# A change to a kernel

A Trainium2 kernel in raw Bass. Each change is traced through the code before it is run; then its result is given, and at the end why.

## The inputs

From the reference program:

~~~python
kernel_name = 'mk_conv_preact_d1_conv_nchw256_20b66c'
_drawn_inputs = setup_inputs
def setup_inputs(seed: int = 0):
    np.random.seed(seed)
    _w = jnp.asarray
    def _rec_inputs():
        import jax
        import jax.numpy as jnp
        _gk = jax.random.key(seed)
        x = -2.928e-05 + 0.1 * jax.random.normal(jax.random.fold_in(_gk, 1), (4, 256, 64, 64), jnp.float32)
        return x
    x = _rec_inputs()
    def _L0_conv_setup():
        import jax, jax.numpy as jnp
        import numpy as np
        B, C, H, W = (4, 256, 64, 64)
        CI = C // 2
        EPS = 1e-05
        key = jax.random.key(seed)
        ks = jax.random.split(key, 3)
        return {'x': jax.random.normal(ks[0], (B, C, H, W), dtype=jnp.float32) * 0.1, 'g_w': jax.random.normal(ks[1], (CI, C), dtype=jnp.float32) * 0.05, 'g_b': jnp.zeros((CI,), dtype=jnp.float32), 'W_w': jax.random.normal(ks[2], (C, CI), dtype=jnp.float32) * 0.05, 'W_b': jnp.zeros((C,), dtype=jnp.float32), 'gamma': jnp.ones((C,), dtype=jnp.float32), 'beta': jnp.zeros((C,), dtype=jnp.float32)}
    _L0_conv_all = _L0_conv_setup()
    _L0_conv_in = {k: v for k, v in _L0_conv_all.items() if k in ('g_w', 'g_b', 'W_w', 'W_b', 'gamma', 'beta', )}
    del _L0_conv_all
    return {
        "x": x,
        "L0_conv_g_w": _L0_conv_in["g_w"],
        "L0_conv_g_b": _L0_conv_in["g_b"],
        "L0_conv_W_w": _L0_conv_in["W_w"],
        "L0_conv_W_b": _L0_conv_in["W_b"],
        "L0_conv_gamma": _L0_conv_in["gamma"],
        "L0_conv_beta": _L0_conv_in["beta"],
    }
def setup_inputs(seed=0):
    import zlib
    import numpy as np
    out = dict(_drawn_inputs(seed))
    spreads = {'L0_conv_g_b': (0.0, 0.1),
     'L0_conv_W_b': (0.0, 0.1),
     'L0_conv_gamma': (1.0, 0.2),
     'L0_conv_beta': (0.0, 0.1)}
    factors = {}
    for name, (base, spread) in spreads.items():
        noise = np.random.default_rng([zlib.crc32(name.encode()), seed]).standard_normal(out[name].shape)
        drawn = base * np.exp(spread * noise) if base else spread * noise
        out[name] = jnp.asarray(drawn.astype(out[name].dtype))
    for name, factor in factors.items():
        out[name] = (out[name] * factor).astype(out[name].dtype)
    return out
~~~

## The kernel

This version passes the check below. Parts that the changes do not touch are left out, as marked.

~~~python
from contextlib import ExitStack
import concourse.bass as bass
from concourse import mybir
F32 = mybir.dt.float32
F32R = mybir.dt.float32r
ALU = mybir.AluOpType
ACT = mybir.ActivationFunctionType
AX = mybir.AxisListType
P = 128
B, C, N = 4, 256, 4096
CI = 128
K = C // P
W = 512
NB = N // W
T = W // P
TPB = NB * T
TILES = NB * TPB
X_CUTS = 2
GROUP = 8
GN_EPS, BN_EPS = 1e-5, 1e-5
SLOTS = 8
LBUFS = 5
HIS, LOS = 3, 2
LAG = 2
HEAD = 12
def pair(i, j):
    return i * NB - i * (i + 1) // 2 + (j - i - 1)
PAIRS = NB * (NB - 1) // 2
CHUNKS = [(j, c) for j in range(NB) for c in range(j, NB)]
CHUNK_NO = {jc: u for u, jc in enumerate(CHUNKS)}
SLOT = [0, 1, 2, 3, 4, 5, 6, 7,
        0, 1, 2, 3, 4, 5, 6,
        7, 0, 1, 2, 3, 4,
        5, 6, 7, 0, 1,
        2, 3, 4, 5,
        6, 7, 1,
        3, 2,
        3]
BEFORE = {u: max((v for v in range(u) if SLOT[v] == SLOT[u]), default=None) for u in range(len(CHUNKS))}
PRODUCTS = [(j, c, t) for j, c in CHUNKS for t in range(T)]
PRODUCT_NO = {jct: s for s, jct in enumerate(PRODUCTS)}
NPROD = len(PRODUCTS)
NLEFT = PAIRS * T
def plan_tiles(j):
    nr, nl = T * (NB - j), T * j
    end = 1 if j < NB - 1 else 0.12
    right = [(end * q / (nr - 1), j + q // T, q % T) for q in range(nr)]
    left = [(0.05 + 0.85 * (q + 0.5) / nl, q // T, q % T) for q in range(nl)]
    return [(c, r) for _, c, r in sorted(right + left)]
ORDER = [plan_tiles(j) for j in range(NB)]
def tile(p):
    j, i = divmod(p, TPB)
    c, r = ORDER[j][i]
    return j, c, r, c < j
LEFT = [p for p in range(TILES) if tile(p)[3]]
RIGHT = [p for p in range(TILES) if not tile(p)[3]]
LEFT_NO = {p: w for w, p in enumerate(LEFT)}
RIGHT_NO = {p: n for n, p in enumerate(RIGHT)}
LEFT_OF = {j: [w for w, p in enumerate(LEFT) if p // TPB == j] for j in range(1, NB)}
PE_SUMS = (NB - 2, NB - 1)
ADDED = [w for w, p in enumerate(LEFT) if p // TPB not in PE_SUMS]
NADD = len(ADDED)
HI_BUF = [p % HIS for p in range(TILES - 1)] + [1]
HI_BEFORE = [max(q for q in range(p - 2 * HIS, p) if HI_BUF[q % TILES] == HI_BUF[p]) for p in range(TILES)]
ADDS_AT = [[w for w in ADDED if min(LEFT[w] + 1, (LEFT[w] // TPB + 1) * TPB - 1) == p] for p in range(TILES)]
IN_PSUM = [p for p in range(TILES) if not tile(p)[3] or p // TPB in PE_SUMS]
PSUM_NO = {p: n for n, p in enumerate(IN_PSUM)}
def last_use(u):
    j, c = CHUNKS[u]
    return j * TPB + ORDER[j].index((c, T - 1))
def plan_products():
    at = {}
    for j in range(1, NB):
        n = T * (NB - j)
        steps = range((j - 1) * TPB, (j - 1) * TPB + 25)
        where = [s for s in steps if not tile(s)[3]]
        more = [s for s in steps if tile(s)[3]]
        lack = n - len(where)
        if lack > 0:
            where = sorted(where + [more[q * len(more) // lack] if more else steps[-1] for q in range(lack)])
        for q in range(n):
            c, t = j + q // T, q % T
            u = CHUNK_NO[j, c]
            step = where[q * len(where) // n]
            if BEFORE[u] is not None:
                step = max(step, last_use(BEFORE[u]) + 1 + (t // 2 if j == 1 else t))
            at[j, c, t] = min(step, j * TPB - 1)
    return at
PRODUCT_STEP = plan_products()
PRODUCTS_AT = [[x for x in PRODUCTS if PRODUCT_STEP.get(x) == s] for s in range(TILES)]
TAKE_STEP = {x: max(s, min(s + 1, x[0] * TPB - 3)) for x, s in PRODUCT_STEP.items()}
TAKES_AT = [[x for x in PRODUCTS if TAKE_STEP.get(x) == s] for s in range(TILES)]
COLS_STEP = {j: max(TAKE_STEP[x] for x in PRODUCTS if x[0] == j) for j in range(1, NB)}
ROWS_STEP = {j: min(COLS_STEP[j] + 1, j * TPB - 1) for j in range(1, NB)}
FIRST_EXP = -5
def plan_exps():
    at = {}
    for j, c in CHUNKS:
        merged = COLS_STEP[j] + 2 if j else 0
        for t in range(T):
            step = j * TPB + ORDER[j].index((c, 0)) - 7 + t
            at[j, c, t] = max(step, min(merged, j * TPB - LAG - 1)) if j else max(step, FIRST_EXP)
    return at
EXP_STEP = plan_exps()
assert all(s < j * TPB - LAG for j, s in COLS_STEP.items())
EXPS_AT = {s: [x for x in PRODUCTS if EXP_STEP[x] == s] for s in range(FIRST_EXP, TILES)}
EXP_NO = {x: n for n, x in enumerate(x for s in range(FIRST_EXP, TILES) for x in EXPS_AT[s])}
LAST_EXP = {j: max(EXP_NO[x] for x in EXP_NO if x[0] == j) for j in range(NB)}
SPILLS = {k: [u for u, (j, c) in enumerate(CHUNKS) if c > j and SLOT[u] == k] for k in range(SLOTS)}
LAST_IN_SLOT = {k: max(u for u in range(len(CHUNKS)) if SLOT[u] == k) for k in range(SLOTS)}
X_AT = (NB - 2) * TPB
STATS_AT = X_AT + 10
GROUP_AT = STATS_AT + NB
XN_AT = GROUP_AT + 4
NEXT_AT = XN_AT + 4
NEXT_PRODUCTS = {NEXT_AT + q: x for q, x in enumerate(PRODUCTS[:T * NB])}
assert max(NEXT_PRODUCTS) + 1 < TILES + FIRST_EXP
SPARE_FROM, SPARE_TO = last_use(LAST_IN_SLOT[0]) + 1, NEXT_AT
def plan_buffers():
    free = [0] * LBUFS + [SPARE_FROM] * T
    held = [None] * (LBUFS + T)
    buf, before, step = [], [], []
    for w, p in enumerate(LEFT):
        spare = p - 9 >= SPARE_FROM and p < SPARE_TO
        k = min(range(LBUFS + (T if spare else 0)), key=lambda k: (free[k], k))
        buf.append(k)
        before.append(held[k])
        step.append(max(p - 9, free[k]))
        held[k] = w
        free[k] = p + (-1 if w >= NADD else 2)
    return buf, before, step
LEFT_BUF, LEFT_BEFORE, LOAD_STEP = plan_buffers()
LOADS = {k: [w for w in range(NLEFT) if LEFT_BUF[w] == k] for k in range(LBUFS + T)}
SLOT_USE = [last_use(LAST_IN_SLOT[k]) for k in range(SLOTS)]
SLOT_USE[0] = max(LEFT[w] for w in range(NLEFT) if LEFT_BUF[w] >= LBUFS)
assert all(EXP_STEP[tile(LEFT[w])[1], tile(LEFT[w])[0], 0] < LEFT[LEFT_BEFORE[w]] - LAG
           for w in range(NLEFT) if LEFT_BEFORE[w] is not None)
SPILLS_AT = {}
for _u, (_j, _c) in enumerate(CHUNKS):
    if _c > _j:
        SPILLS_AT.setdefault(TAKE_STEP.get((_j, _c, T - 1), -1), []).append(_u)
INVERT_AT, TAKE_AT, SCALE_AT, WY_AT = 0, 1, 2, (5, 9)
G_AT = {T * (c - 1) - 1: c for c in range(2, NB)}
NEXT_G_AT = {TILES - 16 + 4 * c: c for c in range(2)}
assert all(s > p for s, c in NEXT_G_AT.items() for p in range(TILES) if tile(p)[1] <= c)
MAXROW_AT = {min(max(ROWS_STEP[j] + 2, LEFT[LEFT_OF[j - 1][-1]] - 1 if j > 1 else 0), LEFT[LEFT_OF[j][0]] - LAG - 1): j
             for j in range(1, NB)}
AHEAD = {s: min(w for w, p in enumerate(LEFT) if p > s + 6) for s in range(GROUP_AT + 2, max(NEXT_G_AT) + 1)}
FQ = 4
FW = N // FQ
PIECES = [(b, q) for b in range(B) for q in range(FQ)]
FIN_AT = {X_AT + 2 + 3 * q: (True, 2, q) for q in range(FQ)}
LAST_PRODUCT = max(max(PRODUCT_STEP.values()), SLOT_USE[0], SLOT_USE[1])
FIN_ORDER = [(True, q // FQ, q % FQ) for q in range(2 * FQ)] + [(False, q // FQ, q % FQ) for q in range(2 * FQ)]
FIN_AT |= {LAST_PRODUCT + 2 + 5 * n // 2: piece for n, piece in enumerate(FIN_ORDER)}
assert min(s for s, piece in FIN_AT.items() if piece[:2] == (False, 1)) > max(SLOT_USE[2], SLOT_USE[3]) + 1
assert max(FIN_AT) < TILES
def plan_shared(more):
    order = []
# ... lines 160 to 175 left out
SHARED = {more: plan_shared(more) for more in (False, True)}
LAST_HEAD_G = max(c for s, c in G_AT.items() if s < HEAD)
def nonlocal_block(nc, x, wg, bg, ww, vec, out):
    spill = nc.dram_tensor("spill", [PAIRS, P, T, W], F32, kind="Internal").ap()
    yd = nc.dram_tensor("yd", [B, CI, N], F32, kind="Internal").ap()
    xd = x.rearrange("b (k p) n -> b p k n", p=P)
    outd = out.rearrange("b (k p) n -> b p k n", p=P)
    with ExitStack() as ctx:
        def sb(name, shape, dt=F32):
            return ctx.enter_context(nc.sbuf_tensor(name, shape, dt))
        def psum(name, shape):
            return ctx.enter_context(nc.psum_tensor(name, shape, F32))
        def sem(name):
            return ctx.enter_context(nc.semaphore(name))
        with ExitStack() as scope:
            def scoped(name, shape):
                return scope.enter_context(nc.sbuf_tensor(name, shape, F32R))
# ... lines 193 to 200 left out
        ring = sb("ring", [P, SLOTS, T, W])
# ... lines 202 to 232 left out
        rsum = sb("rsum", [P, 2, T, NB])
        lsum = sb("lsum", [P, T])
# ... lines 235 to 252 left out
        gn_own = sem("gn_own")
# ... lines 254 to 273 left out
        loaded = [sem(f"loaded{k}") for k in range(LBUFS + T)]
        left_sub = sem("left_sub")
        left_exp = sem("left_exp")
        right_exp = sem("right_exp")
# ... lines 278 to 282 left out
        right_summed = sem("right_summed")
# ... lines 284 to 292 left out
        wy_counted = sem("wy_counted")
        bn_own = sem("bn_own")
        bn_var = sem("bn_var")
        bn_rstd = sem("bn_rstd")
        bn_ready = sem("bn_ready")
        fin_x = [sem(f"fin_x{b}") for b in range(B - 1)]
        fin_x_last = [sem(f"fin_x_last{q}") for q in range(FQ)]
        fin_y = [sem(f"fin_y{b}") for b in range(B)]
        fin_wy = sem("fin_wy")
        fin_scaled = sem("fin_scaled")
        fin_added = sem("fin_added")
        fin_out_first = [sem(f"fin_out_first{q}") for q in range(FQ)]
        fin_out = sem("fin_out")
        block = ctx.enter_context(nc.Block())
        def spill_count(n, u):
            mine = SPILLS[SLOT[u]]
            return n * (16 * len(mine)) + 16 * (mine.index(u) + 1)
        def left_at(w):
            k = LEFT_BUF[w]
            return lbuf[:, k, :] if k < LBUFS else ring[:, 0, k - LBUFS, :]
        def whole(p):
            return pps[:, PSUM_NO[p] % 2, :] if p in PSUM_NO else left_at(LEFT_NO[p])
        @block.sync
        def _(sp):
            def load_x(n, q):
                k, cut = divmod(q, X_CUTS)
                cols = slice(cut * (N // X_CUTS), (cut + 1) * (N // X_CUTS))
                sp.dma_start(xraw[:, k, cols], xd[bass.ds(n, 1), :, k, cols].rearrange("b p n -> p (b n)")
                             ).then_inc(x_in[q], 16)
            def send(n, u):
                sp.wait_ge(f_taken, n * NPROD + PRODUCT_NO[(*CHUNKS[u], T - 1)] + 1)
                sp.dma_start(spill[pair(*CHUNKS[u])], ring[:, SLOT[u], :, :]).then_inc(spilled[SLOT[u]], 16)
            def load_left(b, w):
                j, i, r, _ = tile(LEFT[w])
                v = LEFT_BEFORE[w]
                if v is None and LEFT_BUF[w] < LBUFS:
                    sp.wait_ge(spilled[SLOT[CHUNK_NO[i, j]]], spill_count(b, CHUNK_NO[i, j]))
                elif v is None:
                    sp.wait_ge(tile_used, b * TILES + SPARE_FROM)
                elif v < NADD:
                    sp.wait_ge(left_added, b * NADD + v + 1)
                else:
                    sp.wait_ge(left_exp, b * NLEFT + v + 1)
                sp.dma_start(left_at(w), spill[pair(i, j), :, r, :]).then_inc(loaded[LEFT_BUF[w]], 16)
            def store_y(b, j):
                sp.wait_ge(y_made, b * NB + j + 1)
                sp.dma_start(yd[bass.ds(b, 1), :, j * W:(j + 1) * W].rearrange("b p w -> p (b w)"), yn[:, :]
                             ).then_inc(y_stored, 16)
            def load_final(is_x, b, q):
                cols = slice(q * FW, (q + 1) * FW)
                if is_x:
                    sp.dma_start(fx[b][:, :, cols], xd[b, :, :, cols]
                                 ).then_inc(fin_x[b] if b < B - 1 else fin_x_last[q], 16)
                else:
                    sp.dma_start(fy[b][:, cols], yd[b, :, cols]).then_inc(fin_y[b], 16)
            def step(b, s, more, tail=False):
                if more and s == X_AT:
                    sp.wait_ge(tile_used, b * TILES + max(SLOT_USE[k] for k in range(SLOTS // 2, SLOTS)) + 1)
                    for q in range(K * X_CUTS):
                        load_x(b + 1, q)
# ... lines 353 to 365 left out
                if not more and s in FIN_AT:
                    is_x, n, q = FIN_AT[s]
                    if q == 0:
                        use = {(True, 2): SLOT_USE[4:8], (False, 0): SLOT_USE[0:2], (False, 1): SLOT_USE[2:4]}
                        if (is_x, n) in use:
                            sp.wait_ge(tile_used, b * TILES + max(use[is_x, n]) + 1)
                        if is_x and n == 0:
                            sp.wait_ge(f_made, B * NPROD)
                        if not is_x and n == 0:
                            sp.wait_ge(y_stored, (B - 1) * (16 * NB))
# ... lines 376 to 400 left out
            for f, (b, q) in enumerate(PIECES):
                cols = slice(q * FW, (q + 1) * FW)
                sp.wait_ge(fin_added, f + 1)
                sp.dma_start(outd[b, :, :, cols], fx[b][:, :, cols]
                             ).then_inc(fin_out if b > 0 else fin_out_first[q], 16)
                if b == 1:
                    sp.wait_ge(fin_out_first[q], 16)
# ... lines 408 to 410 left out
        def _(pool):
            def rstd(n):
                pool.wait_ge(gn_var, n + 1)
                nc.gpsimd.tensor_tensor(gst[:, 3, :], gst[:, 2, :], neghalf[:, :], ALU.pow).then_inc(gn_rstd, 1)
            def make_xl(n, c):
                cols = slice(c * W, (c + 1) * W)
                pool.wait_ge(xh_made, n * NB + c + 1)
                nc.gpsimd.tensor_tensor(xl[:, :, cols], xraw[:, :, cols], xh[:, :, cols].bitcast(F32),
                                        ALU.subtract).then_inc(xl_made, 1)
            def make_gl(b, c):
                pool.wait_ge(gh_made, b * NB + c + 1)
                nc.gpsimd.tensor_tensor(gl[:, c, :, :], lacc[:, :].rearrange("p (t c) -> p t c", t=T),
                                        gh[:, c, :, :].bitcast(F32), ALU.subtract).then_inc(gl_made, 1)
            def image(b, more):
                for c in range(len(NEXT_G_AT), NB):
                    make_gl(b, c)
                for w in range(NLEFT):
                    if more and w == AHEAD[GROUP_AT + 2]:
                        rstd(b + 1)
                    for c in range(NB):
                        if more and w == AHEAD[XN_AT + c]:
                            make_xl(b + 1, c)
                    for s, c in NEXT_G_AT.items():
                        if more and w == AHEAD[s]:
                            make_gl(b + 1, c)
                    j = tile(LEFT[w])[0]
                    if w == LEFT_OF[j][0]:
                        pool.wait_ge(maxrow_made, b * (NB - 1) + j)
                    mine = LOADS[LEFT_BUF[w]]
                    pool.wait_ge(loaded[LEFT_BUF[w]], b * (16 * len(mine)) + 16 * (mine.index(w) + 1))
                    nc.gpsimd.tensor_tensor(left_at(w), left_at(w), maxrow[:, :],
                                            ALU.subtract).then_inc(left_sub, 1)
            nc.gpsimd.memset(neghalf[:, :], -0.5)
            nc.gpsimd.memset(ones[:, :], 1.0)
            nc.gpsimd.memset(onesr[:, :].bitcast(F32), 1.0)
            nc.gpsimd.memset(ident[:, :], 0.0)
            nc.gpsimd.memset(gavg[:, :], 1.0 / GROUP).then_inc(zeroed, 1)
            pool.wait_ge(zeroed, 1)
            nc.gpsimd.affine_select(out=ident[:, :], in_=ident[:, :], compare_op=ALU.not_equal, fill=1.0, base=0,
                                    pattern=[[-1, P]], channel_multiplier=1)
            gv = gavg[:, :].rearrange("p (g c) -> p g c", c=GROUP)
            nc.gpsimd.affine_select(out=gv, in_=gv, compare_op=ALU.is_ge, fill=0.0, base=0,
                                    pattern=[[-GROUP, P // GROUP], [0, GROUP]], channel_multiplier=1).then_inc(zeroed, 1)
            pool.wait_ge(zeroed, 2)
            nc.gpsimd.affine_select(out=gv, in_=gv, compare_op=ALU.is_ge, fill=0.0, base=GROUP - 1,
                                    pattern=[[GROUP, P // GROUP], [0, GROUP]], channel_multiplier=-1
                                    ).then_inc(consts_made, 1)
            rstd(0)
            for c in range(NB):
                make_xl(0, c)
            for c in NEXT_G_AT.values():
                make_gl(0, c)
            with pool.Fori(0, B - 1) as b:
                image(b, True)
            image(B - 1, False)
            pool.wait_ge(bn_var, 1)
            nc.gpsimd.tensor_tensor(bnp[:, 0, :], bnp[:, 0, :], neghalf[:, :], ALU.pow).then_inc(bn_rstd, 1)
        @block.scalar
        def _(act):
            def make_xh(n, c):
                act.wait_ge(xn_made, n * NB + c + 1)
                nc.scalar.copy(xh[:, :, c * W:(c + 1) * W], xraw[:, :, c * W:(c + 1) * W]).then_inc(xh_made, 1)
            def make_gh(b, c, first=False):
                if c in NEXT_G_AT.values() and not first:
                    act.wait_ge(tile_used, (b - 1) * TILES + max(p for p in range(TILES) if tile(p)[1] == c) + 1)
                act.wait_ge(g_added, b * NB + c + 1)
                nc.scalar.copy(gh[:, c, :, :], lacc[:, :].rearrange("p (t c) -> p t c", t=T)).then_inc(gh_made, 1)
            def exp_right(b, j, c, t):
                u = CHUNK_NO[j, c]
                if t == 0:
                    act.wait_ge(max_made, b * NB + j + 1)
                    if c > j:
                        act.wait_ge(spilled[SLOT[u]], spill_count(b, u))
                nc.scalar.activation(ring[:, SLOT[u], t, :], ring[:, SLOT[u], t, :], ACT.Exp,
                                     bias=nmax[:, j % 2, t:t + 1], accum_out=rsum[:, j % 2, t, c:c + 1]
                                     ).then_inc(right_exp, 1)
            def take_maxrow(b, j):
                act.wait_ge(rows_made, b * (NB - 1) + j)
                if j > 1:
                    act.wait_ge(left_sub, b * NLEFT + LEFT_OF[j][0])
                nc.scalar.copy(maxrow[:, :], sps).then_inc(maxrow_made, 1)
            def exp_left(b, p):
                w = LEFT_NO[p]
                act.wait_ge(left_sub, b * NLEFT + w + 1)
                if p in PSUM_NO:
                    act.wait_ge(lo_made, b * TILES + IN_PSUM[PSUM_NO[p] - 2] + 1)
                nc.scalar.activation(whole(p), left_at(w), ACT.Exp).then_inc(left_exp, 1)
            def split_hi(b, p, first=False):
                if tile(p)[3]:
                    act.wait_ge(left_exp, b * NLEFT + LEFT_NO[p] + 1)
                else:
                    act.wait_ge(turned, b * (TILES - NLEFT) + RIGHT_NO[p] + 1)
                if HI_BEFORE[p] >= 0 or not first:
                    act.wait_ge(tile_used, b * TILES + HI_BEFORE[p] + 1)
                nc.scalar.copy(phi[:, HI_BUF[p], :], whole(p)).then_inc(hi_made, 1)
            def take_sums(b, j):
                act.wait_ge(tile_used, b * TILES + LEFT[LEFT_OF[j][-1]] + 1)
                nc.scalar.copy(lacc[0:1, :], lps[0:1, :]).then_inc(row_taken, 1)
            def take_inverse(b, j):
                act.wait_ge(inverse_spread, b * NB + j + 1)
                if j > 0:
                    act.wait_ge(wy_made, b * (K * NB) + K * j)
                    act.wait_ge(y_stored, b * (16 * NB) + 16 * j)
                nc.scalar.copy(yn[:, :], lps).then_inc(inverse_taken, 1)
            def step(b, s, more, tail=False, first=False):
                j, i = divmod(s, TPB)
                if tail and s == 0:
# ... lines 518 to 582 left out
        def _(dve):
            def count_x(n, i):
                k, c = divmod(2 * i, NB)
                if c % (NB // X_CUTS) == 0:
                    dve.wait_ge(x_in[k * X_CUTS + c // (NB // X_CUTS)], n * 16 + 16)
                for cc in (c, c + 1):
                    last = nc.vector.bn_stats(bst[:, k, cc, :], xraw[:, k, cc * W:(cc + 1) * W])
                last.then_inc(counted, 1)
            def group(n, stage):
# ... lines 592 to 597 left out
                elif stage == 1:
                    dve.wait_ge(gn_avg, n * 2 + 1)
                    nc.vector.tensor_copy(gst[:, 0, :], sps[:, 0:K]).then_inc(gn_own, 1)
                    dve.wait_ge(gn_own, n * 3 + 1)
                    nc.vector.tensor_tensor(gst[:, 1, :], mv[:, :, 0], gst[:, 0, :], ALU.subtract).then_inc(gn_own, 1)
                    dve.wait_ge(gn_own, n * 3 + 2)
                    nc.vector.tensor_tensor(gst[:, 1, :], gst[:, 1, :], gst[:, 1, :], ALU.mult).then_inc(gn_own, 1)
                    dve.wait_ge(gn_own, n * 3 + 3)
                    nc.vector.tensor_tensor(gst[:, 1, :], gst[:, 1, :], mv[:, :, 1], ALU.add).then_inc(gn_in, 1)
                elif stage == 2:
                    dve.wait_ge(gn_avg, n * 2 + 2)
                    nc.vector.tensor_scalar(gst[:, 2, :], sps[:, K:2 * K], GN_EPS, None, ALU.add).then_inc(gn_var, 1)
                else:
                    dve.wait_ge(gn_rstd, n + 1)
                    nc.vector.tensor_tensor(gnp[:, bass.ds(n, 1), 0, :].rearrange("p b k -> p (b k)"), gst[:, 0, :],
                                            gst[:, 3, :], ALU.mult)
                    nc.vector.tensor_scalar(gnp[:, bass.ds(n, 1), 1, :].rearrange("p b k -> p (b k)"), gst[:, 3, :],
                                            1.0, None, ALU.add).then_inc(gnp_made, 1)
            def make_xn(n, c):
                cols = slice(c * W, (c + 1) * W)
                for k in range(K):
                    last = nc.vector.tensor_scalar(xraw[:, k, cols], xraw[:, k, cols], gst[:, 0, k:k + 1],
                                                   gst[:, 3, k:k + 1], ALU.subtract, ALU.mult)
                last.then_inc(xn_made, 1)
            def add_bias(n, c, first=False):
                dve.wait_ge(g_made, n * NB + c + 1)
                if c == len(NEXT_G_AT) and not first:
                    dve.wait_ge(left_summed, n * (NB - 1))
                elif c > 0:
                    dve.wait_ge(gl_made, n * NB + c)
                elif not first:
                    dve.wait_ge(left_summed, n * (NB - 1) - 1)
                nc.vector.tensor_tensor(lacc[:, :].rearrange("p (t c) -> p t c", t=T),
                                        sps.rearrange("p (t c) -> p t c", t=T),
                                        bgb[:, :].unsqueeze(1).broadcast_to([P, T, CI]), ALU.add).then_inc(g_added, 1)
            def take_f(n, j, c, t, before=True):
                s = PRODUCT_NO[j, c, t]
                u = CHUNK_NO[j, c]
                if t == 0:
                    if BEFORE[u] is not None:
                        dve.wait_ge(tile_used, n * TILES + last_use(BEFORE[u]) + 1)
                    else:
                        if before:
                            dve.wait_ge(tile_used, n * TILES + SLOT_USE[u] + 1 - TILES)
                        if u >= SLOTS // 2:
                            dve.wait_ge(xl_made, n * NB + NB)
                dve.wait_ge(f_made, n * NPROD + s + 1)
                src = fps[:, s % 2, :]
                last = nc.vector.tensor_scalar(ring[:, SLOT[u], t, :], src, 1.0, None, ALU.mult, ALU.max,
                                               accum_out=rowm[:, t, c:c + 1])
                if c > j:
# ... lines 649 to 651 left out
                    else:
                        if t > 0:
                            dve.wait_ge(f_taken, n * NPROD + s)
                        last = nc.vector.tensor_tensor(cm, src, cm, ALU.max)
                last.then_inc(f_taken, 1)
            def merge_max(n, j):
                own_max = rmax[:, j % 2, :]
                steps = n * (2 * NB - 1)
                dve.wait_ge(f_taken, n * NPROD + PRODUCT_NO[j, NB - 1, T - 1] + 1)
                if j == 0:
                    nc.vector.tensor_reduce(own_max, rowm[:, :, j:], AX.X, ALU.max).then_inc(max_own, 1)
                    dve.wait_ge(max_own, steps + 1)
                else:
                    nc.vector.tensor_reduce(mx[:, 0, :], rowm[:, :, j:], AX.X, ALU.max)
                    dve.wait_ge(cols_made, n * (NB - 1) + j)
                    nc.vector.tensor_reduce(mx[:, 1, :], sps.rearrange("p (t c) -> p t c", t=T),
                                            AX.X, ALU.max).then_inc(max_own, 1)
                    dve.wait_ge(max_own, steps + 2 * j)
                    nc.vector.tensor_tensor(own_max, mx[:, 0, :], mx[:, 1, :], ALU.max).then_inc(max_own, 1)
                    dve.wait_ge(max_own, steps + 2 * j + 1)
                nc.vector.tensor_scalar(nmax[:, j % 2, :], own_max, -1.0, None, ALU.mult).then_inc(max_made, 1)
            def split_lo(b, p, first=False):
                dve.wait_ge(hi_made, b * TILES + p + 1)
                if p >= LOS or not first:
                    dve.wait_ge(tile_used, b * TILES + p - LOS + 1)
                nc.vector.tensor_tensor(plo[:, p % LOS, :], whole(p), phi[:, HI_BUF[p], :].bitcast(F32),
                                        ALU.subtract).then_inc(lo_made, 1)
            def add_left(b, w):
                if w == LEFT_OF[LEFT[w] // TPB][0]:
                    if w == 0:
                        dve.wait_ge(gl_made, b * NB + NB)
                    else:
                        dve.wait_ge(left_summed, b * (NB - 1) + LEFT[w] // TPB - 1)
                    nc.vector.tensor_copy(lacc[:, :], left_at(w)).then_inc(left_added, 1)
                else:
                    dve.wait_ge(left_added, b * NADD + w)
                    nc.vector.tensor_tensor(lacc[:, :], left_at(w), lacc[:, :], ALU.add).then_inc(left_added, 1)
            def sum_right(b, j):
                dve.wait_ge(right_exp, b * NPROD + LAST_EXP[j] + 1)
                nc.vector.tensor_reduce(lsum[:, :], rsum[:, j % 2, :, j:], AX.X, ALU.add).then_inc(right_summed, 1)
            def invert(b, j):
                dve.wait_ge(right_summed, b * NB + j + 1)
                if j > 0:
                    dve.wait_ge(left_summed, b * (NB - 1) + j)
                    nc.vector.tensor_tensor(lsum[:, :], lps[:, 0:2 * T].rearrange("p (t o) -> p t o", o=2)[:, :, 0],
                                            lsum[:, :], ALU.add).then_inc(summed, 1)
                    dve.wait_ge(summed, b * (NB - 1) + j)
                nc.vector.reciprocal(linv[:, :], lsum[:, :]).then_inc(inverted, 1)
            def scale(b, j):
                dve.wait_ge(inverse_taken, b * NB + j + 1)
                nc.vector.tensor_tensor(yn[:, :], yps[:, j % 2, :], yn[:, :], ALU.mult).then_inc(y_made, 1)
            def count_wy(b, j, h):
                dve.wait_ge(wy_made, b * (K * NB) + K * j + h + 1)
                nc.vector.bn_stats(bns[:, h, bass.ds(b * NB + j, 1), :].rearrange("p n s -> p (n s)"), sps
                                   ).then_inc(wy_counted, 1)
            def step(b, p, more, tail=False, first=False):
                j, i = divmod(p, TPB)
                split_lo(b, p, first)
                for w in ADDS_AT[p]:
# ... lines 711 to 773 left out
            dve.wait_ge(bn_own, 1)
            nc.vector.tensor_scalar(bnp[:, 0, :], bnmv[:, :, 1], BN_EPS, None, ALU.add).then_inc(bn_var, 1)
            dve.wait_ge(bn_rstd, 1)
            nc.vector.tensor_tensor(bnp[:, 1, :], bnp[:, 0, :], vecs[:, 1, :], ALU.mult)
            nc.vector.tensor_tensor(bnp[:, 2, :], bnmv[:, :, 0], vecs[:, 0, :], ALU.add).then_inc(bn_own, 1)
            dve.wait_ge(bn_own, 2)
            nc.vector.tensor_tensor(bnp[:, 2, :], bnp[:, 2, :], bnp[:, 1, :], ALU.mult)
# ... lines 781 to 783 left out
            dve.wait_ge(bn_own, 4)
            nc.vector.tensor_tensor(bnp[:, 3, :], bnp[:, 2, :], bnp[:, 3, :], ALU.add).then_inc(bn_own, 1)
            dve.wait_ge(bn_own, 5)
            for b in range(B):
# ... lines 788 to 799 left out
        def _(pe):
            last_image = B - 1
            def average(n, stage, first=False):
                if not first:
                    shared_free(n, "gn", 0, stage)
                pe.wait_ge(gn_in, n * 2 + stage + 1)
                nc.tensor.matmul(sps[:, K * stage:K * (stage + 1)], gavg[:, :], gst[:, 1, :] if stage else mv[:, :, 0],
                                 start=True, stop=True).then_inc(gn_avg, 1)
            def multiply(n, j, c, t, first=False):
                s = PRODUCT_NO[j, c, t]
                if j == 0 and t == 0:
                    pe.wait_ge(xl_made, n * NB + c + 1)
                if s >= 2 or not first:
                    pe.wait_ge(f_taken, n * NPROD + s - 1)
                rows = slice(j * W + t * P, j * W + (t + 1) * P)
                cols = slice(c * W, (c + 1) * W)
# ... lines 816 to 820 left out
                last.then_inc(f_made, 1)
            def make_g(b, c, first=False):
                if not first:
                    shared_free(b, "g", 0, c)
                elif c > 0:
                    pe.wait_ge(g_added, c)
                for r in range(T):
                    rows = slice(c * W + r * P, c * W + (r + 1) * P)
                    dst = sps[:, r * CI:(r + 1) * CI]
                    for k in range(K):
                        nc.tensor.matmul(dst, xh[:, k, rows], wgh[:, k, :], start=(k == 0), stop=False)
                        nc.tensor.matmul(dst, xh[:, k, rows], wgl[:, k, :], start=False, stop=False)
                        last = nc.tensor.matmul(dst, xl[:, k, rows], wgh[:, k, :], start=False, stop=(k == K - 1))
                last.then_inc(g_made, 1)
            def turn(b, p, first=False):
                j, c, r, left = tile(p)
                if left:
                    return
                pe.wait_ge(right_exp, b * NPROD + max(EXP_NO[j, c, t] for t in range(T)) + 1)
                n = PSUM_NO[p]
                if n >= 2:
                    pe.wait_ge(lo_made, b * TILES + IN_PSUM[n - 2] + 1)
                elif not first:
                    pe.wait_ge(lo_made, b * TILES + IN_PSUM[n - 2] + 1 - TILES)
                k = SLOT[CHUNK_NO[j, c]]
                for t in range(T):
                    last = nc.tensor.transpose(pps[:, n % 2, t * P:(t + 1) * P],
                                               ring[:, k, t, r * P:(r + 1) * P], ident[:, :])
                last.then_inc(turned, 1)
            def attend(b, p, first=False):
                j, c, r, left = tile(p)
                i = p % TPB
                y = yps[:, j % 2, :]
                if j == 0 and r == 0:
                    pe.wait_ge(gl_made, b * NB + c + 1)
                pe.wait_ge(lo_made, b * TILES + p + 1)
                if i == 0 and j != 1 and not first:
                    pe.wait_ge(y_made, b * NB + j - 1)
                hi, lo = phi[:, HI_BUF[p], :], plo[:, p % LOS, :]
                nc.tensor.matmul(y, gh[:, c, r, :], hi, start=(i == 0), stop=False)
                nc.tensor.matmul(y, gl[:, c, r, :], hi, start=False, stop=False)
                last = nc.tensor.matmul(y, gh[:, c, r, :], lo, start=False, stop=(i == TPB - 1))
                if left and j in PE_SUMS:
                    w = LEFT_NO[p]
                    begin = w == LEFT_OF[j][0]
                    if begin:
                        pe.wait_ge(inverse_taken, b * NB + j)
                    nc.tensor.matmul(lps, onesr[:, :], hi, start=begin, stop=False)
                    last = nc.tensor.matmul(lps, onesr[:, :], lo, start=False, stop=(w == LEFT_OF[j][-1]))
                last.then_inc(tile_used, 1)
            def shared_free(n, kind, j, h=0):
                order = SHARED[not isinstance(n, int)]
                at = next(q for q, use in enumerate(order) if use[1:] == (kind, j, h))
                image = n - order[at][0]
                ahead, kind, j, h = order[at - 1] if at else (0, "g", 0, LAST_HEAD_G)
                n = image + ahead
                if kind == "g":
                    pe.wait_ge(g_added, n * NB + h + 1)
                elif kind == "cols":
                    pe.wait_ge(max_made, n * NB + j + 1)
                elif kind == "rows":
                    pe.wait_ge(maxrow_made, n * (NB - 1) + j)
                elif kind == "gn" and h == 1:
                    pe.wait_ge(gn_var, n + 1)
                elif kind == "wy":
                    pe.wait_ge(wy_counted, n * (K * NB) + K * j + h + 1)
            def turn_cols(b, j):
                shared_free(b, "cols", j)
                pe.wait_ge(f_taken, b * NPROD + PRODUCT_NO[j - 1, j, T - 1] + 1)
                for t in range(T):
                    last = nc.tensor.transpose(sps[:, t * P:(t + 1) * P], colmax[:, j - 1, t * P:(t + 1) * P],
                                               ident[:, :])
                last.then_inc(cols_made, 1)
            def spread_rows(b, j):
                shared_free(b, "rows", j)
                for t in range(T):
                    last = nc.tensor.matmul(sps[:, t * P:(t + 1) * P], rmax[:, j % 2, t:t + 1].broadcast_to([P, P]),
                                            ident[:, :], start=True, stop=True)
                last.then_inc(rows_made, 1)
            def sum_left(b, j):
                if j in PE_SUMS:
                    pe.wait_ge(row_taken, b * len(PE_SUMS) + PE_SUMS.index(j) + 1)
                    src, one = lacc[0:1, :], ones[0:1, :]
                else:
                    pe.wait_ge(left_added, b * NADD + LEFT_OF[j][-1] + 1)
                    pe.wait_ge(inverse_taken, b * NB + j)
                    src, one = lacc[:, :], ones[:, :]
                for t in range(T):
                    last = nc.tensor.matmul(lps[:, 2 * t:2 * t + 2], src[:, t * P:(t + 1) * P], one,
                                            start=True, stop=True)
                last.then_inc(left_summed, 1)
            def spread_inverse(b, j):
                pe.wait_ge(inverted, b * NB + j + 1)
                for t in range(T):
                    last = nc.tensor.matmul(lps[:, t * P:(t + 1) * P], linv[:, t:t + 1].broadcast_to([P, P]),
                                            ident[:, :], start=True, stop=True)
                last.then_inc(inverse_spread, 1)
            def project(b, j, h):
                pe.wait_ge(y_made, b * NB + j + 1)
                shared_free(b, "wy", j, h)
                nc.tensor.matmul(sps, wwt[:, h * P:(h + 1) * P], yn[:, :], start=True, stop=True
                                 ).then_inc(wy_made, 1)
            def step(b, p, more, tail=False, first=False):
                j, i = divmod(p, TPB)
                if p + LAG < TILES:
# ... lines 926 to 953 left out
                if more and p - GROUP_AT in (0, 1):
                    average(b + 1, p - GROUP_AT)
            pe.wait_ge(consts_made, 1)
            for stage in range(2):
                average(0, stage, first=True)
            for x3 in PRODUCTS[:T * NB]:
                multiply(0, *x3, first=True)
            pe.wait_ge(wg_lo, 1)
            for c in NEXT_G_AT.values():
                make_g(0, c, first=True)
# ... lines 964 to 978 left out
            for f, (b, q) in enumerate(PIECES):
                if f == 0:
                    pe.wait_ge(wy_counted, B * K * NB)
                if f >= 2:
                    pe.wait_ge(fin_added, f - 1)
                if q == 0:
                    pe.wait_ge(fin_y[b], 16 * FQ)
                for k in range(K):
                    for h in range(FW // W):
# ... lines 988 to 990 left out
_INS = ("x", "wg", "bg", "ww", "vec")
def kernel(x, L0_conv_g_w, L0_conv_g_b, L0_conv_W_w, L0_conv_W_b, L0_conv_gamma, L0_conv_beta):
# ... lines 993 to 1005 left out
    args = [nc.dram_tensor(f"{n}_dram", given[n].shape, F32, kind="ExternalInput").ap() for n in _INS]
    out = nc.dram_tensor("out_dram", (B, C, N), F32, kind="ExternalOutput").ap()
# ... lines 1008 to 1011 left out
~~~

## The check

Each version is built for the chip and then run in the instruction-level simulator with its race detector on. The run must end, and the outputs must be finite and agree with the reference within bounds. A version can fail by a data race, a semaphore race, a deadlock, NaN or inf, wrong values, a read of memory that it has not written, or a refusal by the build. The simulator fills memory that was never written with NaN and refuses most reads of bytes that still belong to an earlier tile. The race detector takes semaphore waits and drains, with what follows from them, as order. Queue order serves between TensorE's matmuls and transposes, except in the row-tile case below; on another engine it does not order a compute instruction's write after an earlier compute instruction's read, whatever the distance. It also counts as data races, when nothing orders them, two engines on one PSUM bank and 32-partition quadrant, reads included; two matmuls from different row tiles of one tiling mode into one bank and quadrant; and two Pool instructions in which different Q7 cores both read or both write the same 16 partitions, the cores being counted from each operand's start partition. A wait on an engine's compute instruction covers its earlier compute instructions. Most reads of SBUF or PSUM bytes last written under another tensor's name are refused, padding included.

## Change 1, to the kernel above

~~~diff
--- before.py
+++ after.py
@@ -40,19 +40,29 @@
 PRODUCTS = [(j, c, t) for j, c in CHUNKS for t in range(T)]
 PRODUCT_NO = {jct: s for s, jct in enumerate(PRODUCTS)}
 NPROD = len(PRODUCTS)
-NLEFT = PAIRS * T
+def turned_self(j, c):
+    return c == j and 0 < j < NB - 1
 def plan_tiles(j):
-    nr, nl = T * (NB - j), T * j
-    end = 1 if j < NB - 1 else 0.12
-    right = [(end * q / (nr - 1), j + q // T, q % T) for q in range(nr)]
+    first = j + 1 if turned_self(j, j) else j
+    nr, nl = T * (NB - first), T * j
+    if j == NB - 1:
+        at = [0.04 * q for q in range(nr)]
+    elif j == NB - 2:
+        at = [0, 0.9, 0.95, 1]
+    else:
+        at = [q / (nr - 1) for q in range(nr)]
+    right = [(at[q], first + q // T, q % T) for q in range(nr)]
     left = [(0.05 + 0.85 * (q + 0.5) / nl, q // T, q % T) for q in range(nl)]
+    if first > j:
+        left += [(0.05 + 0.05 * q, j, q) for q in range(T)]
     return [(c, r) for _, c, r in sorted(right + left)]
 ORDER = [plan_tiles(j) for j in range(NB)]
 def tile(p):
     j, i = divmod(p, TPB)
     c, r = ORDER[j][i]
-    return j, c, r, c < j
+    return j, c, r, c < j or turned_self(j, c)
 LEFT = [p for p in range(TILES) if tile(p)[3]]
+NLEFT = len(LEFT)
 RIGHT = [p for p in range(TILES) if not tile(p)[3]]
 LEFT_NO = {p: w for w, p in enumerate(LEFT)}
 RIGHT_NO = {p: n for n, p in enumerate(RIGHT)}
@@ -78,13 +88,14 @@
         lack = n - len(where)
         if lack > 0:
             where = sorted(where + [more[q * len(more) // lack] if more else steps[-1] for q in range(lack)])
+        made = 0
         for q in range(n):
             c, t = j + q // T, q % T
             u = CHUNK_NO[j, c]
             step = where[q * len(where) // n]
             if BEFORE[u] is not None:
                 step = max(step, last_use(BEFORE[u]) + 1 + (t // 2 if j == 1 else t))
-            at[j, c, t] = min(step, j * TPB - 1)
+            at[j, c, t] = made = min(max(step, made), j * TPB - 1)
     return at
 PRODUCT_STEP = plan_products()
 PRODUCTS_AT = [[x for x in PRODUCTS if PRODUCT_STEP.get(x) == s] for s in range(TILES)]
@@ -96,6 +107,8 @@
 def plan_exps():
     at = {}
     for j, c in CHUNKS:
+        if turned_self(j, c):
+            continue
         merged = COLS_STEP[j] + 2 if j else 0
         for t in range(T):
             step = j * TPB + ORDER[j].index((c, 0)) - 7 + t
@@ -103,8 +116,9 @@
     return at
 EXP_STEP = plan_exps()
 assert all(s < j * TPB - LAG for j, s in COLS_STEP.items())
-EXPS_AT = {s: [x for x in PRODUCTS if EXP_STEP[x] == s] for s in range(FIRST_EXP, TILES)}
+EXPS_AT = {s: [x for x in PRODUCTS if EXP_STEP.get(x) == s] for s in range(FIRST_EXP, TILES)}
 EXP_NO = {x: n for n, x in enumerate(x for s in range(FIRST_EXP, TILES) for x in EXPS_AT[s])}
+NEXP = len(EXP_NO)
 LAST_EXP = {j: max(EXP_NO[x] for x in EXP_NO if x[0] == j) for j in range(NB)}
 SPILLS = {k: [u for u, (j, c) in enumerate(CHUNKS) if c > j and SLOT[u] == k] for k in range(SLOTS)}
 LAST_IN_SLOT = {k: max(u for u in range(len(CHUNKS)) if SLOT[u] == k) for k in range(SLOTS)}
@@ -121,6 +135,11 @@
     held = [None] * (LBUFS + T)
     buf, before, step = [], [], []
     for w, p in enumerate(LEFT):
+        if turned_self(*tile(p)[:2]):
+            buf.append(None)
+            before.append(None)
+            step.append(None)
+            continue
         spare = p - 9 >= SPARE_FROM and p < SPARE_TO
         k = min(range(LBUFS + (T if spare else 0)), key=lambda k: (free[k], k))
         buf.append(k)
@@ -132,7 +151,7 @@
 LEFT_BUF, LEFT_BEFORE, LOAD_STEP = plan_buffers()
 LOADS = {k: [w for w in range(NLEFT) if LEFT_BUF[w] == k] for k in range(LBUFS + T)}
 SLOT_USE = [last_use(LAST_IN_SLOT[k]) for k in range(SLOTS)]
-SLOT_USE[0] = max(LEFT[w] for w in range(NLEFT) if LEFT_BUF[w] >= LBUFS)
+SLOT_USE[0] = max(LEFT[w] for w in range(NLEFT) if LEFT_BUF[w] is not None and LEFT_BUF[w] >= LBUFS)
 assert all(EXP_STEP[tile(LEFT[w])[1], tile(LEFT[w])[0], 0] < LEFT[LEFT_BEFORE[w]] - LAG
            for w in range(NLEFT) if LEFT_BEFORE[w] is not None)
 SPILLS_AT = {}
@@ -308,6 +327,9 @@
             mine = SPILLS[SLOT[u]]
             return n * (16 * len(mine)) + 16 * (mine.index(u) + 1)
         def left_at(w):
+            j, c, row, _ = tile(LEFT[w])
+            if turned_self(j, c):
+                return ring[:, SLOT[CHUNK_NO[j, c]], row, :]
             k = LEFT_BUF[w]
             return lbuf[:, k, :] if k < LBUFS else ring[:, 0, k - LBUFS, :]
         def whole(p):
@@ -436,8 +458,9 @@
                     j = tile(LEFT[w])[0]
                     if w == LEFT_OF[j][0]:
                         pool.wait_ge(maxrow_made, b * (NB - 1) + j)
-                    mine = LOADS[LEFT_BUF[w]]
-                    pool.wait_ge(loaded[LEFT_BUF[w]], b * (16 * len(mine)) + 16 * (mine.index(w) + 1))
+                    if LEFT_BUF[w] is not None:
+                        mine = LOADS[LEFT_BUF[w]]
+                        pool.wait_ge(loaded[LEFT_BUF[w]], b * (16 * len(mine)) + 16 * (mine.index(w) + 1))
                     nc.gpsimd.tensor_tensor(left_at(w), left_at(w), maxrow[:, :],
                                             ALU.subtract).then_inc(left_sub, 1)
             nc.gpsimd.memset(neghalf[:, :], -0.5)
@@ -687,8 +710,9 @@
                     dve.wait_ge(left_added, b * NADD + w)
                     nc.vector.tensor_tensor(lacc[:, :], left_at(w), lacc[:, :], ALU.add).then_inc(left_added, 1)
             def sum_right(b, j):
-                dve.wait_ge(right_exp, b * NPROD + LAST_EXP[j] + 1)
-                nc.vector.tensor_reduce(lsum[:, :], rsum[:, j % 2, :, j:], AX.X, ALU.add).then_inc(right_summed, 1)
+                dve.wait_ge(right_exp, b * NEXP + LAST_EXP[j] + 1)
+                first = j + 1 if turned_self(j, j) else j
+                nc.vector.tensor_reduce(lsum[:, :], rsum[:, j % 2, :, first:], AX.X, ALU.add).then_inc(right_summed, 1)
             def invert(b, j):
                 dve.wait_ge(right_summed, b * NB + j + 1)
                 if j > 0:
@@ -836,7 +860,7 @@
                 j, c, r, left = tile(p)
                 if left:
                     return
-                pe.wait_ge(right_exp, b * NPROD + max(EXP_NO[j, c, t] for t in range(T)) + 1)
+                pe.wait_ge(right_exp, b * NEXP + max(EXP_NO[j, c, t] for t in range(T)) + 1)
                 n = PSUM_NO[p]
                 if n >= 2:
                     pe.wait_ge(lo_made, b * TILES + IN_PSUM[n - 2] + 1)
@@ -880,7 +904,9 @@
                     pe.wait_ge(max_made, n * NB + j + 1)
                 elif kind == "rows":
                     pe.wait_ge(maxrow_made, n * (NB - 1) + j)
-                elif kind == "gn" and h == 1:
+                elif kind == "gn" and h == 0:
+                    pe.wait_ge(gn_own, n * 3 + 1)
+                elif kind == "gn":
                     pe.wait_ge(gn_var, n + 1)
                 elif kind == "wy":
                     pe.wait_ge(wy_counted, n * (K * NB) + K * j + h + 1)
~~~

### Trace

**Step 1. Hunks.**
- `turned_self`, `plan_tiles`, `tile`, `NLEFT`: diagonal chunks of j=1..6 become left tiles, and the tile orders move.
- `plan_products`: steps become monotone. `plan_exps`, `NEXP`: diagonal exps vanish, so `right_exp` counts `NEXP` per image.
- `plan_buffers`, `left_at`, pool `image`: diagonal rows stay in `ring` with no load.
- `sum_right`: reads `rsum` from `first`.
- `shared_free`: after gn 0 the next user of `sps` waits on `gn_own`.

**Step 2. Is a diagonal row usable unturned?** The product of block j with itself is symmetric, so `ring[:, slot, r, :]` holds rows r against all 512 queries, which is the transposed tile. Pool subtracts `maxrow` and ScalarE takes Exp without an accumulator. The sum moves to `lacc`, or to `lps` for j=6. `sum_right` starts at `j + 1`, so it skips the unwritten `rsum` column. Values agree.

**Step 3. Who wrote the ring row before Pool reads it?** Pool waits `maxrow_made`. That copy waits `rows_made`, and the row spread reads `rmax`, made by `merge_max` after its `f_taken` wait. That chain reaches the take, provided the `shared_free` predecessor of the rows supplies `max_made` to PE. The hidden order matters there and is taken up in step 7.

**Step 4. Slot reuse after a diagonal.** Chunk (2,3) reuses slot 0 of (1,1). `add_left` now reads that ring on VectorE, and `take_f` writes it on VectorE, where queue order does not order a write after a read. Row 3 is added at step `last_use + 1`. The take of t=3 waits `f_made`, whose multiply waits `f_taken` for t=1, and that take comes after the add. Rows 0 and 1 are covered by `tile_used` of row 3 through `lo_made`. Row 2 is covered by the t=0 take. Closed.

**Step 5. Counts and None entries.** `right_exp` is awaited in `sum_right` and `turn`, both changed to `NEXP`. `left_exp`, `left_sub` and `left_added` scale by `NLEFT` and `NADD`, both recomputed. The assertion on `LEFT_BEFORE` skips diagonals, whose entry is None. How the omitted sync step selects loads by `LOAD_STEP` is not shown.

**Step 6. Final-load assertions.** `SPARE_FROM` is 122, since (3,6) ends at index 25 of j=3. From p=133 the nine buffers rotate, spares falling at positions 2 to 5. In j=6 the last spare is the sixteenth non-diagonal left, index 20, p=212. So `SLOT_USE[0]` is 212 and `LAST_PRODUCT` is 212. The last final piece lands at 212+2+37=251, below 256. The `(False, 1)` pieces start at 244, above 230. Both assertions hold.

**Step 7. The shared `sps` order in j=6.** The new `gn` branch suggests that something other than gn 1 can follow gn 0, so the steps need numbers.

ORDER[6] values are right at 0, .9, .95, 1; diagonals at .05, .10, .15, .20; lefts at .0677 + .0354q. Diagonal row 3 has index 8, so `last_use` of (6,6) is 200. Lefts fill indices 1 to 28, the last at p=220.

Products of (7,7): `steps` is 192..216, only 192 is not left, and `more` adds 193, 201, 209. With the slot-3 bound 201+t the steps are 201, 202, 203, 209. The last `TAKE_STEP` is 210. So `COLS_STEP[7]` = 210 and `ROWS_STEP[7]` = 211.

`GROUP_AT` is 192+10+8=210, so gn 0 runs at PE step 210 and gn 1 at 211. `average` is the last statement of the PE `step`, visible just before `pe.wait_ge(consts_made, 1)`. The calls of `turn_cols` and `spread_rows` are in omitted lines of `step`, which precede it. By the plan, the order is cols 7, gn 0, rows 7, gn 1.

**Step 8. Does the old code have this order?** Before, (6,3) sat at index 14, `last_use` 206, last product 210, take 211. Cols 7 was at 211 and rows 7 at 212, after gn 1. So rows 7 held `sps` past 212 with no gn behind it; the next projections come at 229 by `WY_AT`. The order is new.

**Step 9. What does gn 1 wait on now?** `average(b + 1, 1)` calls `shared_free(n, "gn", 0, 1)`. Its predecessor is rows 7, so PE runs `pe.wait_ge(maxrow_made, n * (NB - 1) + j)` with j=7, at the end of step 211.

`MAXROW_AT` for j=7 is min(max(211+2, 220-1), 226-2-1) = 219. ScalarE therefore copies `maxrow` in its step 219, eight steps later than PE's block.

**Step 10. Can ScalarE reach step 219 while PE stands at 211?** By the assertion `EXP_STEP ... < LEFT[...] - LAG`, exps run about LAG=2 steps ahead of attends. Before step 219 ScalarE must have run `split_hi` for tiles up to about 218. `split_hi(218)` waits `tile_used` for `HI_BEFORE[218]`=215, that is 216 tiles. PE has attended at most p=211, so the count is 212 at most. Even a lead of a tile or two does not help: `split_hi(215)` needs tile 212. The omitted ScalarE step fixes the exact lead, but the gap of eight exceeds it.

**Step 11. Could another chain release it?** `maxrow_made` is raised only by `take_maxrow`, which is in ScalarE order and itself waits `left_sub` for all j=6 lefts. The count j=7 cannot be met by older increments, since each image adds exactly seven. The cycle is PE on `maxrow_made`, ScalarE on `tile_used`, which PE raises. It arises in the first image, since `more` is True there.

**Step 12. The new wait itself.** `gn_own` rises three times per image, the first just after the copy out of `sps`. `gn_own, n * 3 + 1` is the right count for rows 7 after gn 0. It closes the overwrite of the averages but not the block behind it.

**Step 13. Forecast.** The arithmetic, the slot reuse and the assertions close. The moved products put rows 7 between the two averages, and gn 1 then waits for a copy planned at 219. The cycle does not depend on the schedule; the reservation is the omitted `plan_shared` and step lines. A hang in image 0 near tile 211 is expected.

Verdict before the run: it deadlocks (chance of passing: 13 in 100).

### Result

The version deadlocked.

~~~text
DeadlockException: Deadlock detected!
simulate(): machine quiescent with 8 timeline(s) still parked — deadlock:
  Core 0: ACT waits for DVE, DVE waits for PE, PE waits for ACT.
  The program has branches, so an instruction said to be still to come may never run.
  Core 0: ACT is stuck at I-3856 (Activation, kernel.py:520): lo_made (Sem152) is 213 and must be >= 214. DVE I-6028 (TensorTensor, kernel.py:700) adds 1 on each pass of its loop, and DVE is stuck in that loop at I-8303; 499 more instructions would add to it.
  Core 0: DVE is stuck at I-8303 (TensorScalarPtr, kernel.py:632): gn_avg (Sem112) is 3 and must be >= 4. PE I-14187 (Matmult, kernel.py:830) adds 1 on each pass of its loop, and PE is stuck in that loop at I-14209; 1 more instruction would add to it.
  Core 0: PE is stuck at I-14209 (RegisterAlu, just before kernel.py:830): maxrow_made (Sem129) is 6 and must be >= 7. ACT I-2126 (TensorCopy, kernel.py:514) adds 1 on each pass of its loop, and ACT is stuck in that loop at I-3856; 13 more instructions would add to it.
  Core 0: SP is stuck at I-567 (DMACopy, kernel.py:358): left_exp (Sem148) is 102 and must be >= 103. ACT I-2132 (Activation, kernel.py:520) adds 1 on each pass of its loop, and ACT is stuck in that loop at I-3856; 271 more instructions would add to it.
  Core 0: PL is stuck at I-1430 (TensorTensor, kernel.py:436): gn_var (Sem113) is 1 and must be >= 2. DVE I-8303 (TensorScalarPtr, kernel.py:632) would
~~~

## Trying a fix

Steps 7 to 10 of the trace found this cycle: PE at maxrow_made 6, needing 7, is gn 1 behind rows 7. It leaves DVE at gn_avg 3, needing 4, and ACT at lo_made 213, needing 214. The repair must put rows 7 after both averages, since its copy waits for the j=6 lefts.

~~~diff
--- before.py
+++ after.py
@@ -126,4 +126,5 @@
 STATS_AT = X_AT + 10
 GROUP_AT = STATS_AT + NB
+ROWS_STEP[NB - 1] = max(ROWS_STEP[NB - 1], GROUP_AT + 2)
 XN_AT = GROUP_AT + 4
 NEXT_AT = XN_AT + 4
~~~

Rows 7 moves from step 211 to 212, behind gn 1, and then waits only for gn_var, which VectorE raises once gn 1 is done. MAXROW_AT stays 219, so the copy keeps its place. The order cols 7, gn 0, gn 1, rows 7 keeps max_made ahead of the spread. The left-out plan_shared and step lines likely both read ROWS_STEP. The main risk is a race or a stall later in the image that the deadlock hid. Chance of passing: 82 in 100.

The patched version passed the check.

The run confirms that placing rows 7 behind both averages removes the deadlock; the patched version was not run on a chip. The patch cures the fault and gives up one planned step of rows 7. Moving the (7,7) products later in `plan_products` may be another place; it was not tried. "Steps 7 to 10 of the trace found this cycle" is too much: they found the blocked average, but not the links through `lo_made` and `gn_avg`. Its reading of left-out lines is borne out only indirectly.

## Why change 1 failed

PE runs its queue in order, so a wait for the release of `sps` must not stand in front of work on which that release depends, on any engine in between. The code sets up this danger: `shared_free` makes each user wait for the signal that releases its predecessor's use of `sps`, and for rows 7 that is `maxrow_made`.

Before the change the plan protected these lines: cols 7 at 212 and rows 7 at 213, after both averages.

A chip would hang too: the Trainium skill's page on debugging hangs names unsatisfiable waits as a cause.

The trace in hindsight. The forecast of the trace was right. Steps 7 and 9 decided it, and both hold.

Step 8 is false in "last product 210, take 211": where[4] is 211, so the product is at 211, the take and cols 7 at 212, and "rows 7 at 212" should be 213. The order it claims to be new is still new.

Step 11 is false in "ScalarE on `tile_used`, which PE raises": ScalarE stops on `lo_made`, VectorE on `gn_avg`, and PE closes the ring. Step 10 left VectorE out, so it placed the stop too simply.

Steps 7, 9 and 10 rested partly on left-out `step` and `plan_shared` lines. The deadlock message bears out the blocked average, and the patched version, which moves only rows 7, passes.

To carry over. When a change moves planned steps of users of one shared buffer, rebuild their order and check, for each user, that the release of its predecessor does not lie behind work that waits on that user, following every engine in between.
